# A change to a kernel

A Trainium2 kernel in raw Bass. Each change is traced through the code before it is run; then its result is given, and at the end why.

## The inputs

From the reference program:

~~~python
kernel_name = 'mk_adaln_d1_jaxref_r4_da4f79'
~~~

The reference program's inputs, by name, type and shape:

~~~text
L0_attn_x: float32 [4, 512, 512]
L0_attn_W_qkv: float32 [1536, 512]
L0_attn_b_qkv: float32 [1536]
L0_attn_W_out: float32 [512, 512]
L0_attn_b_out: float32 [512]
L0_ffn_Wg: float32 [8, 512, 512]
L0_ffn_Wu: float32 [8, 512, 512]
L0_ffn_Wd: float32 [8, 512, 512]
L0_ffn_Ga: float32 [2, 512, 64]
L0_ffn_Gb: float32 [2, 64, 512]
L0_ffn_Ua: float32 [2, 512, 64]
L0_ffn_Ub: float32 [2, 64, 512]
L0_ffn_Da: float32 [2, 512, 64]
L0_ffn_Db: float32 [2, 64, 512]
L0_ffn_Wr: float32 [512, 8]
L0_ffn_temperature: float32 [1]
L0_c: float32 [4, 512]
L0_wmod: float32 [512, 3072]
~~~

## The kernel

This version passes the check below. Parts that the changes do not touch are left out, as marked.

~~~python
import concourse.bass as bass
from concourse import mybir
from contextlib import ExitStack
f32 = mybir.dt.float32
f32r = mybir.dt.float32r
bf16 = mybir.dt.bfloat16
ALU = mybir.AluOpType
ACT = mybir.ActivationFunctionType
AX = mybir.AxisListType
ds = bass.ds
P = 128
NB, S, D = 4, 512, 512
H, DK = 16, 32
NC = D // P
NT = S // P
HG = P // DK
NG = H // HG
NE, F, R, NL = 8, 512, 64, 2
NF = F // P
# ... lines 20 to 26 left out
GOLDEN_UPPER = 0.5
FROM_ONE = ("proj_read0", "proj_read1", "h_lo_done", "rope_done", "stk_in0", "stk_in1", "stk_in2", "stk_in3", "mneg_in", "mneg_done", "s_read",
            "p_ready", "pv_ready", "oz_read", "o_lo_done", "x2_stored", "h2_stored", "qk_lo_done",
# ... lines 30 to 36 stand in the diff
        NM = 3
        x_in = norm["x_in"]
        ROWS = (2, 5, 0, 1, 3, 4)
        wmod = sb("wmod_sb", [P, NM, NC, D])
        wraw = sb("wraw", [P, 2, 4 * D])
        cT = sb("cT", [P, NC, NB])
        scT = sb("scT", [P, NC, NB])
# ... lines 44 to 53 stand in the diff
        w_in = [sem(f"w_in{r}") for r in range(2)]
        mod_ready = sem("mod_ready")
        silu_c = sem("silu_c")
        row_read, turned = sem("row_read"), sem("turned")
        gate_pos, gate_mag, gate_row = (sem(n) for n in ("gate_pos", "gate_mag", "gate_row"))
        gate_out = sem("gate_out")
        lora_ready, lora_read = sem("lora_ready"), sem("lora_read")
        delta_out = [sem("delta_out0"), sem("delta_out1")]
        split_hi, split_lo, brow_hi, wr_hi = sem("split_hi"), sem("split_lo"), sem("brow_hi"), sem("wr_hi")
        with nc.Block() as block:
            @block.sync
            def _(sp):
# ... lines 66 to 78 left out
                sp.dma_start(lora_a[:, :, :, :], dram["lora_a"]).then_inc(lora_in, 16)
                sp.dma_start(lora_b[:, :, :, :], dram["lora_b"]).then_inc(lora_in, 16)
                row_in(2)
                chunk_in(0)
                chunk_in(1)
                sp.dma_start(keep["x"][:, :, :], dram["x"][0].rearrange("(t p) d -> p t d", p=P)).then_inc(x_in, 16)
                row_in(3)
# ... lines 86 to 97 stand in the diff
                      .then_inc(delta_out[n % 2], 16)
                for semaphore in one.values():
                    sp.sem_inc(semaphore, 1)
                sp.wait_ge(gate_out, 16)
                sp.wait_ge(tab_in, 16 * 8)
                for half in delta_out:
                    sp.wait_ge(half, 16 * NL * 3 // 2)
# ... lines 105 to 111 left out
                    nc.gpsimd.tensor_tensor(keep["wout_lo"][:, c, :], wraw[:, c % 2, 3 * D:4 * D],
                                            keep["wout_hi"][:, c, :].bitcast(f32), ALU.subtract).then_inc(split_lo, 1)
            @block.tensor
            def _(pe):
                def mod_row(n):
# ... lines 117 to 121 left out
                    elif n == 5:
                        pe.wait_ge(row_read, 1)
                    for kc in range(NC):
                        last = nc.tensor.matmul(ps[0:NB, 5 + n % 3, :], scT[:, kc, :], wmod[:, n % NM, kc, :],
                                                start=(kc == 0), stop=(kc == NC - 1))
                    last.then_inc(mod_ready, 1)
                def mod_turn(n):
                    pe.wait_ge(row_read, n - 1)
                    if n == 2:
# ... lines 131 to 137 stand in the diff
                mod_row(0)
                mod_row(1)
                pe.wait_ge(lora_in, 32)
                for n in range(NL * 3):
# ... lines 142 to 153 left out
            def _(act):
                act.wait_ge(c_in, 16)
                nc.scalar.activation(scT[:, :, :], cT[:, :, :], ACT.Silu).then_inc(silu_c, 1)
                for c in range(NC):
                    act.wait_ge(w_in[c % 2], 16 * (c // 2 + 1))
# ... lines 159 to 165 stand in the diff
                  .then_inc(norm["sd_done"], 1)
            @block.vector
            def _(dve):
                nc.vector.memset(keep["stk"][KHL:KMAX, :, 1, :, :].bitcast(f32), 1.0)
                nc.vector.memset(keep["eps"][:, :], EPS).then_inc(norm["eps_set"], 1)
                nc.vector.memset(keep["ones"][:, :], 1.0)
                nc.vector.memset(keep["ones_row"][:, :].bitcast(f32), 1.0)
                nc.vector.memset(keep["wr_hl"][:, :, :].bitcast(f32), 0.0).then_inc(wr_hi, 1)
                for q in range(2):
# ... lines 175 to 189 stand in the diff
                    if n >= 2:
                        dve.wait_ge(delta_out[n % 2], 16 * (n // 2))
                    for t in range(NF):
                        k = n * NF + t
                        dve.wait_ge(lora_ready, k + 1)
                        if m < 2:
                            dst = delta[:, n % 2, :, t * P:(t + 1) * P]
                            src = ps[:, k % 4, :].rearrange("p (t f) -> p t f", t=NF)
                        else:
                            dst, src = delta[:, n % 2, t, :], ps[:, k % 4, :]
                        nc.vector.tensor_copy(dst, src).then_inc(lora_read, 1)
                    if n < 4:
                        row = n + 2
                        dve.wait_ge(mod_ready, row + 1)
                        if n < 2:
# ... lines 205 to 211 stand in the diff
                            nc.vector.bn_stats(keep["stats"][:, t, :], keep["x"][:, t, :]).then_inc(norm["bn_done"], 1)
                        dve.wait_ge(norm["bn_done"], NT)
                        for t in range(NT):
                            nc.vector.bn_aggr(keep["mv"][:, t, :], keep["stats"][:, t, :]).then_inc(norm["mv_done"], 1)
                nq = NC * NB
                dve.wait_ge(turned, 4)
                for q in range(4):
                    nc.vector.tensor_scalar(keep["modT"][:, q * nq:(q + 1) * nq], ps[:, 4, q * nq:(q + 1) * nq],
# ... lines 220 to 226 stand in the diff
                nc.vector.reciprocal(keep["rstd"][:, :], keep["sd"][:, :]).then_inc(norm["rstd_done"], 1)
                dve.wait_ge(wr_hi, 2)
                nc.vector.tensor_tensor(keep["wr_hl"][:, :, NE:2 * NE], wr, keep["wr_hl"][:, :, 0:NE].bitcast(f32), ALU.subtract)
                dve.wait_ge(norm["rstd_done"], 1)
                for t in range(NT):
                    nc.vector.tensor_scalar(keep["x"][:, t, :], keep["x"][:, t, :], keep["mv"][:, t, 0:1], keep["rstd"][:, t:t + 1],
                                            ALU.subtract, ALU.mult).then_inc(norm["xn_done"], 1)
S_UNITS = [[(3, 0)], [(2, 0), (0, 384)], [(1, 0)]]
ST_UNITS = [[(0, 0)], [(1, 0), (3, 384)], [(2, 0)]]
PCOL = {0: 0, 1: 512, 3: 896, 2: 1024}
PW = 1280
NU = 3 * H
# ... lines 239 to 241 left out
QK = lambda g: ("qk", (2 * g, 2 * g + 1))
MT = lambda g: ("max", (g,))
FOUR = range(NT)
U_FIRST = bank_uses(("norm", FOUR), QK(0), ("v", FOUR), QK(1), MT(0))
# ... lines 246 to 252 stand in the diff
        wqkv_hi, wqkv_lo, wout_hi, wout_lo = (keep[n] for n in ("wqkv_hi", "wqkv_lo", "wout_hi", "wout_lo"))
        stk, modT, lg = keep["stk"], keep["modT"], keep["lg"]
# ... lines 255 to 257 left out
        h_hi = sb("h_hi", [P, NC, S], f32r)
        h_lo = sb("h_lo", [P, NC, S], f32r)
        probs = sb("probs", [P, HG, PW])
        v = sb("v", [P, NT, D])
        o_hi = sb("o_hi", [P, NG, S], f32r)
        o_lo = sb("o_lo", [P, NG, S], f32r)
# ... lines 264 to 273 stand in the diff
        spare = sb("spare", [1, 1])
        mx = sb("mx", [P, HG, NT])
        mneg_hi = sb("mneg_hi", [HG * NT, P], f32r)
        mneg_lo = sb("mneg_lo", [HG * NT, P], f32r)
        ps = ctx.enter_context(nc.psum_tensor("ps_att", [P, 8, 512], f32))
        BS, BST, BP, BO, BZ = 0, 2, 4, 6, 7
        xn2 = probs[:, :, :].rearrange("p a b -> p (a b)")[:, 0:NT * D].rearrange("p (t d) -> p t d", t=NT)
        x_in, ga_in = norm["x_in"], sem("ga_in")
# ... lines 282 to 284 left out
        proj_ready = sem("proj_ready")
        proj_read = [one["proj_read0"], one["proj_read1"]]
        rot_done, sin_done, cos_done, rope_done = sem("rot_done"), sem("sin_done"), sem("cos_done"), one["rope_done"]
        qk_hi_done, qk_lo_done = sem("qk_hi_done"), one["qk_lo_done"]
        stk_in = [one[f"stk_in{j}"] for j in range(HG)]
        s_ready, s_read, st_ready, p_ready = sem("s_ready"), one["s_read"], sem("st_ready"), one["p_ready"]
        mneg_done, mneg_in, pv_ready, oz_read = (one[n] for n in ("mneg_done", "mneg_in", "pv_ready", "oz_read"))
        zinv_done, o_done, o_hi_done, o_lo_done = sem("zinv_done"), sem("o_done"), sem("o_hi_done"), one["o_lo_done"]
        x2_done, x2_stored, h2_stored = sem("x2_done"), one["x2_stored"], one["h2_stored"]
        lg_part, fold_base, fold_done = sem("lg_part"), sem("fold_base"), sem("fold_done")
# ... lines 295 to 302 left out
            def taken(self, eng, *key):
                past(eng, proj_read[self.bank(*key)], len(U_BATCH) // 2 * self.b + (self.base + self.table[key]) // 2 + 1)
            def free(self, eng, *key):
                past(eng, proj_read[self.bank(*key)], len(U_BATCH) // 2 * self.b + (self.base + self.table[key]) // 2)
            def read(self, *key):
                return proj_read[self.bank(*key)]
            def out(self, *key):
                return ps[:, BP + self.bank(*key), :]
        assert len(U_BATCH) % 2 == 0
        first_uses = Uses(U_FIRST, 0, 0)
        uses_of = lambda b, more: Uses(U_BATCH if more else U_LAST, b)
        def norm_number(b, second, more=True):
            return 2 * b + (2 if second and more else 1)
# ... lines 316 to 321 left out
        def carry():
            nc.vector.memset(spare[:, :], 0.0)
        with nc.Block() as block:
            @block.sync
            def _(sp):
# ... lines 327 to 340 left out
                def batch(b, more):
# ... lines 342 to 353 left out
                    if not more:
                        uses.full(sp, "qk", 2 * NG - 1)
                        past(sp, h2_stored, 32 * (NB - 1))
                        for t in range(NB - 1):
# ... lines 358 to 363 stand in the diff
                    if more:
                        n = norm_number(b, True)
                        sp.wait_ge(h_hi_done, NC * n + NC)
                        sp.dma_start(dram["h2"][0, ds(b, 1)].rearrange("o p n -> p (o n)"),
                                     o_hi[:, :, :].bitcast(f32).rearrange("p c s -> p (c s)")).then_inc(h2_stored, 16)
                        past(sp, h_lo_done, NC * n + NC)
                        sp.dma_start(dram["h2"][1, ds(b, 1)].rearrange("o p n -> p (o n)"),
                                     o_lo[:, :, :].bitcast(f32).rearrange("p c s -> p (c s)")).then_inc(h2_stored, 16)
# ... lines 372 to 426 left out
            def _(act):
                def deviation(n):
                    act.wait_ge(mv_done, NT * n + NT)
                    nc.scalar.activation(sd[:, :], mv[:, :, 1], ACT.Sqrt, bias=eps[:, 0:1]).then_inc(sd_done, 1)
# ... lines 431 to 434 left out
                def add_bias(b, r, uses):
                    uses.full(act, "qk", r)
                    m = NG * (r % 2) + r // 2 % NG
                    past(act, qk_lo_done, 2 * NG * b + max(r - 1, 0))
                    nc.scalar.activation(rt[:, r % 2, :], uses.out("qk", r), ACT.Identity,
                                         bias=keep["bias"][:, m:m + 1]).then_inc(uses.read("qk", r), 1)
# ... lines 441 to 457 left out
                def exps(b, g, j):
                    if j == 0:
                        past(act, pv_ready, NG * b + g)
                    for n, unit in enumerate(ST_UNITS):
                        k = NU // NG * g + 3 * j + n
                        act.wait_ge(st_ready, NU * b + k + 1)
                        c0 = PCOL[unit[0][0]]
                        w = sum(S - t * P for t, _ in unit)
                        nc.scalar.activation(probs[:, j, c0:c0 + w], ps[:, BST + k % 2, 0:w], ACT.Exp, scale=SCALE)\
                          .then_inc(p_ready, 1)
                def o_high(b, g):
# ... lines 469 to 471 left out
                    nc.scalar.activation(o_hi[:, g, :], ofull[:, :], ACT.Copy).then_inc(o_hi_done, 1)
                def batch(b, more):
                    uses = uses_of(b, more)
# ... lines 475 to 507 stand in the diff
                    o_high(b, NG - 1)
                    if more:
# ... lines 510 to 524 left out
            def _(dve):
                def statistics(t):
                    nc.vector.bn_stats(stats[:, t, :], x[:, t, :]).then_inc(bn_done, 1)
                def aggregate(n):
                    dve.wait_ge(bn_done, NT * n + NT)
                    carry()
                    for t in range(NT):
                        nc.vector.bn_aggr(mv[:, t, :], stats[:, t, :]).then_inc(mv_done, 1)
                def normalise(n, out):
                    dve.wait_ge(sd_done, n + 1)
                    nc.vector.reciprocal(rstd[:, :], sd[:, :]).then_inc(rstd_done, 1)
                    dve.wait_ge(rstd_done, n + 1)
                    for t in range(NT):
                        nc.vector.tensor_scalar(out[:, t, :], x[:, t, :], mv[:, t, 0:1], rstd[:, t:t + 1],
                                                ALU.subtract, ALU.mult).then_inc(xn_done, 1)
# ... lines 540 to 543 left out
                def first_norm_out(n, b, uses, chunks=FOUR):
                    for c in chunks:
                        uses.full(dve, "norm", c)
                        modulate(n, c, uses.out("norm", c), b, SA, CA, max(c - 1, 0) if uses is first_uses
                                 else NC * n + c - 1).then_inc(uses.read("norm", c), 1)
                def second_norm_out(n, b):
# ... lines 550 to 576 stand in the diff
                                            mneg_hi[:, :].bitcast(f32), ALU.subtract).then_inc(uses.read("max", g), 1)
                def finish(b, g):
                    past(dve, pv_ready, NG * b + g + 1)
                    past(dve, oz_read, NG * b + g)
                    nc.vector.reciprocal(zinv[:, :], ps[:, BZ, :]).then_inc(zinv_done, 1)
                    dve.wait_ge(zinv_done, NG * b + g + 1)
                    past(dve, o_lo_done, NG * b + g)
                    nc.vector.tensor_tensor(ofull[:, :], ps[:, BO, :], zinv[:, :], ALU.mult).then_inc(oz_read, 1)
                    past(dve, oz_read, NG * b + g + 1)
                    nc.vector.tensor_scalar(ofull[:, :], ofull[:, :], keep["bias"][:, 2 * NG + g:2 * NG + g + 1], None,
                                            ALU.add).then_inc(o_done, 1)
                def batch(b, more):
                    uses = uses_of(b, more)
                    for g in range(NG):
                        qk_here = g < 2 or more
                        max_here = g < NG - 1 or more
                        if g == 2 and more:
# ... lines 594 to 621 stand in the diff
                    dve.wait_ge(x_in, 32 * b + (48 if more else 32))
                    for t in range(NT):
# ... lines 624 to 637 left out
                    nc.vector.tensor_copy(lgp[:, :, :], uses.out("lg", 0)[:, 0:NT * 2 * NE].rearrange("p (t e) -> p t e", t=NT))\
                      .then_inc(uses.read("lg", 0), 1)
                    uses.taken(dve, "lg", 0)
                    nc.vector.tensor_tensor(lg[:, ds(b * NT * NE, NT * NE)].rearrange("p (t e) -> p t e", t=NT),
# ... lines 642 to 651 stand in the diff
            def _(pe):
                def transposes(n, xn, uses, chunks=FOUR):
                    pe.wait_ge(xn_done, NT * n + NT)
                    for c in chunks:
                        uses.free(pe, "norm", c)
                        for t in range(NT):
                            last = nc.tensor.transpose(uses.out("norm", c)[:, t * P:(t + 1) * P], xn[:, t, c * P:(c + 1) * P],
                                                       keep["ident"][:, :])
                        last.then_inc(proj_ready, 1)
                def transposes2(n):
                    for t in range(NT):
                        pe.wait_ge(xn_done, NT * n + t + 1)
                        for c in range(NC):
                            last = nc.tensor.transpose(ps[:, c, t * P:(t + 1) * P], xn2[:, t, c * P:(c + 1) * P],
# ... lines 666 to 676 stand in the diff
                    past(pe, h_lo_done, NC * n + c + 1)
                def qk_chunk(r, c, uses, n=None):
                    o = (NG * (r % 2) + r // 2 % NG) * P
                    out = uses.out("qk", r)
                    if c == 0:
                        uses.free(pe, "qk", r)
                    if n is not None:
                        chunk_split(n, c)
                    nc.tensor.matmul(out, wqkv_hi[:, c, o:o + P], h_hi[:, c, :], start=(c == 0), stop=False)
                    nc.tensor.matmul(out, wqkv_hi[:, c, o:o + P], h_lo[:, c, :], start=False, stop=False)
                    last = nc.tensor.matmul(out, wqkv_lo[:, c, o:o + P], h_hi[:, c, :], start=False, stop=(c == NC - 1))
                    if c == NC - 1:
                        last.then_inc(proj_ready, 1)
                def qk_tile(r, uses, n=None):
                    for c in range(NC):
                        qk_chunk(r, c, uses, n)
# ... lines 693 to 727 left out
                def weighted(b, g, bk):
# ... lines 729 to 731 left out
                    for t in range(NT):
                        for j in range(HG):
                            h = HG * g + j
                            lhs = v[:, t, h * DK:(h + 1) * DK] if bk == BO else keep["ones"][:, :]
                            last = nc.tensor.matmul(ps[j * DK:(j + 1) * DK, bk, t * P:S], lhs,
                                                    probs[:, j, PCOL[t]:PCOL[t] + S - t * P],
                                                    start=(t == 0), stop=(t == NT - 1))
                    if bk == BZ:
                        last.then_inc(pv_ready, 1)
                def batch(b, more):
                    uses = uses_of(b, more)
# ... lines 743 to 756 stand in the diff
                            for n in range(3):
                                scores(b, g + 1, HG - 1, n)
                        if g == 1 and more:
                            transposes(norm_number(b, False), x, uses, (0, 1))
# ... lines 761 to 763 left out
                        weighted(b, g, BZ)
                        if g == 1 and more:
# ... lines 766 to 782 stand in the diff
                    for c in range(NC):
                        chunk_split(n, c)
                        for m, part in enumerate(second_norm(more)):
                            last = nc.tensor.matmul(uses.out("lgt", 0), keep["wr_hl"][:, c, :], part[:, c, :],
                                                    start=(c == 0 and m == 0), stop=(c == NC - 1 and m == 1))
                    last.then_inc(proj_ready, 1)
                    uses.taken(pe, "lgt", 0)
                    uses.free(pe, "lg", 0)
                    for t in range(NT):
                        last = nc.tensor.matmul(uses.out("lg", 0)[:, t * 2 * NE:(t + 1) * 2 * NE], lgt[:, t * P:(t + 1) * P],
                                                keep["ident"][0:2 * NE, 0:2 * NE], start=True, stop=True)
                    last.then_inc(proj_ready, 1)
                transposes(0, x, first_uses)
                qk_tile(0, first_uses, 0)
# ... lines 797 to 817 stand in the diff
        mid = sb("mid", [P, 2, S])
        down = sb("down", [P, 2, D])
        gb = sb("gb", [P, NB * D])
        rw = sb("rw", [P, NB * NT, NE])
        ps = ctx.enter_context(nc.psum_tensor("ps_exp", [P, 8, 512], f32))
# ... lines 823 to 831 stand in the diff
        d_ready, d_read, acc_done = one["d_ready"], one["d_read"], one["acc_done"]
        r_act, r_dve, t_in, y_out = sem("r_act"), sem("r_dve"), sem("t_in"), sem("y_out")
        RN = N * NE
        ra, rb, rc, rd, re_, rank = (
            down[:, :, :].rearrange("p a b -> p (a b)")[:, n * RN:(n + 1) * RN] for n in range(6))
        R_Z, R_DIST = 2, 6
        r_sum = sb("r_sum", [P, 4, N])
        temp = sb("temp", [P, 2])
# ... lines 840 to 854 stand in the diff
                for k, (m, t) in enumerate(ORDER):
                    piece_in(1, k, dram["wfold"][(3 + m) * NF + t])
                with sp.Fori(NL, NE) as e:
# ... lines 858 to 903 left out
            def _(act):
                def split_high(e, k):
                    m, t = ORDER[k]
                    r = k % NRAW
                    act.wait_ge(raw_in[r], 16 * (NW // NRAW) * e + 16 * (k // NRAW + 1))
                    nc.scalar.activation(w_hi[:, m, t, :], raw[:, r, :], ACT.Copy).then_inc(w_hi_done, 1)
                def expert(e, more):
# ... lines 911 to 925 left out
                    if more:
                        for k in range(NW):
                            m, t = ORDER[k]
                            if m == 0:
                                act.wait_ge(u_ready, N * e + NF * (NB - 1) + t + 1)
# ... lines 931 to 942 stand in the diff
                expert(NE - 1, False)
            @block.vector
# ... lines 945 to 1022 left out
                    def three(out, parts):
                        for n, (l_hi, l_lo, r_hi, r_lo) in enumerate(parts):
                            nc.tensor.matmul(out, l_hi, r_hi, start=(n == 0), stop=False)
                            nc.tensor.matmul(out, l_hi, r_lo, start=False, stop=False)
                            last = nc.tensor.matmul(out, l_lo, r_hi, start=False, stop=(n == len(parts) - 1))
                        return last
# ... lines 1029 to 1062 left out
def adaln_block(nc, dram, out):
    with ExitStack() as top:
        lg = top.enter_context(nc.sbuf_tensor("lg", [P, NB * NT * NE], f32))
# ... lines 1066 to 1071 stand in the diff
            keep = {"lg": lg, "h2_hi": h2_hi, "h2_lo": h2_lo}
            for part, h2 in (("hi", h2_hi), ("lo", h2_lo)):
                keep["wqkv_" + part] = h2[:, 0:NB - 1].rearrange("p b c s -> p (b c s)").rearrange("p (c n) -> p c n", c=NC)
                keep["wout_" + part] = h2[:, NB - 1]
            for name, shape, dt in (
# ... lines 1077 to 1079 left out
                    ("modT", [P, 4 * NC * NB], f32), ("cos", [P, S], f32), ("sin", [P, S], f32), ("ident", [P, P], f32),
                    ("identb", [P, P], bf16), ("maskS", [P, P], bf16), ("maskT", [P, P], bf16),
                    ("bias", [P, 3 * NG], f32), ("ones", [P, DK], f32), ("ones_row", [1, P], f32r),
# ... lines 1083 to 1091 stand in the diff
    import concourse.bacc as bacc
    from concourse.bass_utils import run_bass_kernel_spmd as run
    a = {k.replace("L0_", ""): np.asarray(v) for k, v in inputs.items()}
# ... lines 1095 to 1123 left out
    data["rank"] = np.tile((NE - np.arange(NE)).astype(np.float32), (P, NB * NT))
    nc = bacc.Bacc("TRN2", target_bir_lowering=False, num_devices=1)
    arrays, dram = {}, {}
# ... lines 1127 to 1129 left out
        dram[name] = nc.dram_tensor("in_" + name, value.shape, mybir.dt.from_np(value.dtype), kind="ExternalInput").ap()
    for name, shape in (("gates", (2, NB, D)), ("delta", (NL * 3 * NF, P, D)), ("x2", (NB, P, NT * D)), ("h2", (2, NB, P, NC * S)),
                        ("wfold", (NL * 3 * NF, P, D))):
        dram[name] = nc.dram_tensor(name + "_scratch", shape, f32, kind="Internal").ap()
# ... lines 1134 to 1137 left out
~~~

## The check

Each version is built for the chip and then run in the instruction-level simulator with its race detector on. The run must end, and the outputs must be finite and agree with the reference within bounds. A version can fail by a data race, a semaphore race, a deadlock, NaN or inf, wrong values, a read of memory that it has not written, or a refusal by the build. The simulator fills memory that was never written with NaN and refuses most reads of bytes that still belong to an earlier tile. The race detector takes semaphore waits and drains, with what follows from them, as order. Queue order serves between TensorE's matmuls and transposes, except in the row-tile case below; on another engine it does not order a compute instruction's write after an earlier compute instruction's read, whatever the distance. It also counts as data races, when nothing orders them, two engines on one PSUM bank and 32-partition quadrant, reads included; two matmuls from different row tiles of one tiling mode into one bank and quadrant; and two Pool instructions in which different Q7 cores both read or both write the same 16 partitions, the cores being counted from each operand's start partition. A wait on an engine's compute instruction covers its earlier compute instructions. Most reads of SBUF or PSUM bytes last written under another tensor's name are refused, padding included.

## Change 1, to the kernel above

~~~diff
--- before.py
+++ after.py
@@ -30,7 +30,7 @@
             "mid_done", "d_ready", "acc_done", "ht_done", "mid_lo_done", "silu_done", "d_read")
 def past(eng, semaphore, n):
     eng.wait_ge(semaphore, n + 1)
-def prepare_block(nc, dram, keep, one, norm):
+def prepare_block(nc, dram, keep, one, norm, raw):
     with ExitStack() as ctx:
         sb = lambda n, s, d=f32: ctx.enter_context(nc.sbuf_tensor(n, s, d))
         sem = lambda n: ctx.enter_context(nc.semaphore(n))
@@ -44,10 +44,9 @@
         lora_a = sb("lora_a", [R, NL, 3, D])
         lora_b = sb("lora_b", [R, NL, 3, D])
         delta = sb("delta", [P, 2, NF, D])
-        mrow = sb("mrow", [NB, 2, D])
-        gpos, gmag = mrow[:, 0], mrow[:, 1]
-        grow = sb("grow", [NB, 2, D])
-        brow = sb("brow", [1, D])
+        mrow = [sb("mrow0", [NB, D])[:, :], raw[0:NB, 3]]
+        gpos, gmag = mrow
+        grow, brow = raw[0:NB, 0:2], raw[0:1, 2]
         ps = ctx.enter_context(nc.psum_tensor("ps_prep", [P, 8, 512], f32))
         c_in, lora_in, tab_in, ident_in = (sem(n) for n in ("c_in", "lora_in", "tab_in", "ident_in"))
         wmod_in = [sem(f"wmod_in{r}") for r in range(NM)]
@@ -86,12 +85,12 @@
                 row_in(4)
                 for name in ("cos", "sin", "identb", "maskS", "maskT", "bias", "wr"):
                     sp.dma_start(keep[name][:, :], dram[name]).then_inc(tab_in, 16)
-                sp.dma_start(brow[:, :], dram["bout"]).then_inc(tab_in, 16)
+                sp.dma_start(brow, dram["bout"]).then_inc(tab_in, 16)
                 chunk_in(2)
                 row_in(5)
                 chunk_in(3)
                 sp.wait_ge(gate_row, 2)
-                sp.dma_start(dram["gates"].rearrange("g b d -> b g d"), grow[:, :, :]).then_inc(gate_out, 16)
+                sp.dma_start(dram["gates"].rearrange("g b d -> b g d"), grow).then_inc(gate_out, 16)
                 for n in range(NL * 3):
                     sp.wait_ge(lora_read, NF * (n + 1))
                     sp.dma_start(dram["delta"][n * NF:(n + 1) * NF].rearrange("t p f -> p t f"), delta[:, n % 2])\
@@ -131,7 +130,7 @@
                         pe.wait_ge(ident_in, 16)
                     for dc in range(NC):
                         o = ((n - 2) * NC + dc) * NB
-                        last = nc.tensor.matmul(ps[:, 4, o:o + NB], mrow[:, n % 2, dc * P:(dc + 1) * P],
+                        last = nc.tensor.matmul(ps[:, 4, o:o + NB], mrow[n % 2][:, dc * P:(dc + 1) * P],
                                                 keep["ident"][0:NB, 0:NB], start=True, stop=True)
                     last.then_inc(turned, 1)
                 pe.wait_ge(silu_c, 1)
@@ -159,7 +158,7 @@
                     nc.scalar.activation(keep["wqkv_hi"][:, c, :], wraw[:, c % 2, 0:3 * D], ACT.Copy).then_inc(split_hi, 1)
                     nc.scalar.activation(keep["wout_hi"][:, c, :], wraw[:, c % 2, 3 * D:4 * D], ACT.Copy).then_inc(split_hi, 1)
                 act.wait_ge(tab_in, 16 * 8)
-                nc.scalar.activation(keep["bout_hi"][:, :], brow[:, :], ACT.Copy).then_inc(brow_hi, 1)
+                nc.scalar.activation(keep["bout_hi"][:, :], brow, ACT.Copy).then_inc(brow_hi, 1)
                 act.wait_ge(norm["mv_done"], NT)
                 act.wait_ge(norm["eps_set"], 1)
                 nc.scalar.activation(keep["sd"][:, :], keep["mv"][:, :, 1], ACT.Sqrt, bias=keep["eps"][:, 0:1])\
@@ -175,15 +174,15 @@
                     dve.wait_ge(mod_ready, 1 + q)
                     if q:
                         dve.wait_ge(gate_row, q)
-                    nc.vector.tensor_scalar(gpos[:, :], ps[0:NB, 5 + q, :], 0.0, 2.0, ALU.is_ge, ALU.mult).then_inc(gate_pos, 1)
-                    nc.vector.tensor_copy(gmag[:, :], ps[0:NB, 5 + q, :]).then_inc(gate_mag, 1)
+                    nc.vector.tensor_scalar(gpos, ps[0:NB, 5 + q, :], 0.0, 2.0, ALU.is_ge, ALU.mult).then_inc(gate_pos, 1)
+                    nc.vector.tensor_copy(gmag, ps[0:NB, 5 + q, :]).then_inc(gate_mag, 1)
                     dve.wait_ge(gate_mag, 3 * q + 1)
-                    nc.vector.scalar_tensor_tensor(gmag[:, :], gmag[:, :], -1.0, gmag[:, :], ALU.mult, ALU.max).then_inc(gate_mag, 1)
+                    nc.vector.scalar_tensor_tensor(gmag, gmag, -1.0, gmag, ALU.mult, ALU.max).then_inc(gate_mag, 1)
                     dve.wait_ge(gate_mag, 3 * q + 2)
-                    nc.vector.tensor_scalar(gmag[:, :], gmag[:, :], 0.25, None, ALU.max).then_inc(gate_mag, 1)
+                    nc.vector.tensor_scalar(gmag, gmag, 0.25, None, ALU.max).then_inc(gate_mag, 1)
                     dve.wait_ge(gate_mag, 3 * q + 3)
                     dve.wait_ge(gate_pos, q + 1)
-                    nc.vector.scalar_tensor_tensor(grow[:, q, :], gpos[:, :], -1.0, gmag[:, :], ALU.add, ALU.mult)\
+                    nc.vector.scalar_tensor_tensor(raw[0:NB, q, :], gpos, -1.0, gmag, ALU.add, ALU.mult)\
                       .then_inc(gate_row, 1)
                 for n in range(NL * 3):
                     e, m = n // 3, n % 3
@@ -205,7 +204,7 @@
                             dve.wait_ge(gate_row, 2)
                         else:
                             dve.wait_ge(turned, n - 1)
-                        nc.vector.tensor_copy(mrow[:, row % 2, :], ps[0:NB, 5 + row % 3, :]).then_inc(row_read, 1)
+                        nc.vector.tensor_copy(mrow[row % 2], ps[0:NB, 5 + row % 3, :]).then_inc(row_read, 1)
                     if n == 2:
                         dve.wait_ge(x_in, 16)
                         for t in range(NT):
@@ -220,7 +219,7 @@
                                             1.0 if q in (CA, CB) else 0.0, None, ALU.add)
                 wr = keep["wr"][:, :].rearrange("p (c e) -> p c e", c=NC)
                 dve.wait_ge(brow_hi, 1)
-                nc.vector.tensor_tensor(keep["bout_lo"][:, :], brow[:, :], keep["bout_hi"][:, :].bitcast(f32), ALU.subtract)
+                nc.vector.tensor_tensor(keep["bout_lo"][:, :], brow, keep["bout_hi"][:, :].bitcast(f32), ALU.subtract)
                 dve.wait_ge(wr_hi, 1)
                 nc.vector.tensor_copy(keep["wr_hl"][:, :, 0:NE], wr).then_inc(wr_hi, 1)
                 dve.wait_ge(norm["sd_done"], 1)
@@ -246,7 +245,9 @@
 U_BATCH = bank_uses(QK(2), MT(1), QK(3), ("norm", (0, 1)), MT(2), ("norm", (2, 3)), QK(4), MT(3), QK(5), MT(4),
                     ("v", FOUR), ("out", FOUR), ("lgt", (0,)), ("lg", (0,)))
 U_LAST = bank_uses(QK(2), MT(1), QK(3), MT(2), MT(3), ("out", FOUR), ("lgt", (0,)), ("lg", (0,)))
-def attend_block(nc, dram, keep, one, norm, h_in):
+ORDER = [(m, t) for t in range(NF) for m in (0, 1)] + [(2, t) for t in range(NF)]
+NRAW = 4
+def attend_block(nc, dram, keep, one, norm, h_in, raw, raw_in):
     with ExitStack() as ctx:
         sb = lambda n, s, d=f32: ctx.enter_context(nc.sbuf_tensor(n, s, d))
         sem = lambda n: ctx.enter_context(nc.semaphore(n))
@@ -264,10 +265,7 @@
         qk = sb("qk", [P, 4, S], f32r)
         ht = sb("ht", [P, 2, S])
         rt = sb("rt", [P, 2, S])
-        rrot = sb("rrot", [P, S])
-        rcos = sb("rcos", [P, S])
-        zinv = sb("zinv", [P, S])
-        ofull = sb("ofull", [P, S])
+        rrot, rcos, zinv, ofull = (raw[:, k] for k in range(4))
         proj = rt
         lgt = sb("lgt", [2 * NE, S])
         lgp = sb("lgp", [P, NT, 2 * NE])
@@ -358,6 +356,13 @@
                             for part, h2 in enumerate((keep["h2_hi"], keep["h2_lo"])):
                                 sp.dma_start(h2[:, t].rearrange("p c s -> p (c s)").bitcast(f32), dram["h2"][part, t])\
                                   .then_inc(h_in[t], 16)
+                        sp.wait_ge(fold_done, 16 * NB)
+                        for k, (m, t) in enumerate(ORDER[:NRAW]):
+                            if k == 0:
+                                past(sp, rope_done, 2 * NG * NB)
+                            elif k == 2:
+                                past(sp, o_lo_done, NG * NB)
+                            sp.dma_start(raw[:, k, :], dram["wfold"][m * NF + t]).then_inc(raw_in[k], 16)
                     sp.wait_ge(x2_done, NT * b + NT)
                     sp.dma_start(dram["x2"][ds(b, 1)].rearrange("o p n -> p (o n)"), x[:, :, :].rearrange("p t d -> p (t d)"))\
                       .then_inc(x2_stored, 16)
@@ -475,33 +480,29 @@
                     next_norm = lambda c: h_high(norm_number(b, False), h_hi, lambda c: uses.taken(act, "norm", c), (c, c + 1))
                     for g in range(NG):
                         qk_here = g < 2 or more
-                        if g == 1 and more:
-                            deviation(norm_number(b, False))
-                        late = g == 2
                         exps(b, g, 0)
-                        if late and more:
+                        if g == 2 and more:
                             next_norm(2)
-                        if qk_here and not late:
+                        exps(b, g, 1)
+                        if qk_here and g != 2:
                             add_bias(b, 2 * g + 4, uses)
-                        exps(b, g, 1)
-                        if qk_here and not late:
-                            add_bias(b, 2 * g + 5, uses)
                         if g:
                             o_high(b, g - 1)
-                        if qk_here and late:
-                            add_bias(b, 2 * g + 4, uses)
                         exps(b, g, 2)
-                        if qk_here and late:
-                            add_bias(b, 2 * g + 5, uses)
                         if qk_here:
+                            add_bias(b, 2 * g + (4 if g == 2 else 5), uses)
                             qk_high(b, 2 * g + 4)
                         exps(b, g, 3)
+                        if qk_here and g == 2:
+                            add_bias(b, 2 * g + 5, uses)
                         if qk_here:
                             qk_high(b, 2 * g + 5)
                         if g == 1 and more:
                             next_norm(0)
                         if g < NG - 1 or more:
                             max_high(b, g + 1, uses)
+                        if g == 0 and more:
+                            deviation(norm_number(b, False))
                     if more:
                         values(uses, 0)
                         values(uses, 1)
@@ -550,27 +551,29 @@
                     for c in range(NC):
                         dve.wait_ge(lnt_ready, NC * b + c + 1)
                         modulate(n, c, ps[:, c, :], b, SB, CB, NC * n + c - 1).then_inc(ht_done, 1)
-                def rotate(b, r, uses):
-                    past(dve, rope_done, 2 * NG * b + r)
-                    uses.taken(dve, "qk", r)
-                    carry()
-                    nc.vector.stream_shuffle(rrot[:, :], rt[:, r % 2, :], [(i + DK // 2) % DK for i in range(DK)])\
-                      .then_inc(rot_done, 1)
-                    dve.wait_ge(rot_done, 2 * NG * b + r + 1)
-                    nc.vector.tensor_tensor(rrot[:, :], rrot[:, :], keep["sin"][:, :], ALU.mult).then_inc(sin_done, 1)
-                    dve.wait_ge(sin_done, 2 * NG * b + r + 1)
-                    dve.wait_ge(cos_done, 2 * NG * b + r + 1)
-                    nc.vector.tensor_tensor(rt[:, r % 2, :], rrot[:, :], rcos[:, :], ALU.add).then_inc(rope_done, 1)
-                def maxima(b, g, j):
-                    if j == 0:
+                def rotate(b, r, uses, part):
+                    if part == 0:
+                        past(dve, rope_done, 2 * NG * b + r)
+                        uses.taken(dve, "qk", r)
+                        carry()
+                        nc.vector.stream_shuffle(rrot[:, :], rt[:, r % 2, :], [(i + DK // 2) % DK for i in range(DK)])\
+                          .then_inc(rot_done, 1)
+                    elif part == 1:
+                        dve.wait_ge(rot_done, 2 * NG * b + r + 1)
+                        nc.vector.tensor_tensor(rrot[:, :], rrot[:, :], keep["sin"][:, :], ALU.mult).then_inc(sin_done, 1)
+                    else:
+                        dve.wait_ge(sin_done, 2 * NG * b + r + 1)
+                        dve.wait_ge(cos_done, 2 * NG * b + r + 1)
+                        nc.vector.tensor_tensor(rt[:, r % 2, :], rrot[:, :], rcos[:, :], ALU.add).then_inc(rope_done, 1)
+                def maxima(b, g, j, n):
+                    if j == 0 and n == 0:
                         past(dve, mneg_done, NG * b + g)
-                    for n, unit in enumerate(S_UNITS):
-                        k = NU // NG * g + 3 * j + n
-                        dve.wait_ge(s_ready, NU * b + k + 1)
-                        for t, c0 in unit:
-                            last = nc.vector.tensor_reduce(mx[:, j, t:t + 1], ps[:, BS + k % 2, c0:c0 + (t + 1) * P],
-                                                           AX.X, ALU.max, negate=True)
-                        last.then_inc(s_read, 1)
+                    k = NU // NG * g + 3 * j + n
+                    dve.wait_ge(s_ready, NU * b + k + 1)
+                    for t, c0 in S_UNITS[n]:
+                        last = nc.vector.tensor_reduce(mx[:, j, t:t + 1], ps[:, BS + k % 2, c0:c0 + (t + 1) * P],
+                                                       AX.X, ALU.max, negate=True)
+                    last.then_inc(s_read, 1)
                 def max_low(b, g, uses):
                     past(dve, mneg_done, NG * b + g + 1)
                     nc.vector.tensor_tensor(mneg_lo[:, :], uses.out("max", g)[0:HG * NT, 0:P],
@@ -594,28 +597,25 @@
                             first_norm_out(norm_number(b, False), b + 1, uses, (2, 3))
                         if g:
                             finish(b, g - 1)
+                        for j in range(HG):
+                            turn = 2 * g + 3 + j
+                            for n in range(3):
+                                if qk_here and j in (1, 2):
+                                    rotate(b, turn, uses, n)
+                                if max_here:
+                                    maxima(b, g + 1, j, n)
+                            if g == 0 and more:
+                                if j == 0:
+                                    dve.wait_ge(x_in, 32 * b + 32)
+                                statistics(j)
+                            elif g == 1 and more and j == 2:
+                                normalise(norm_number(b, False), x)
+                        if g == 1 and more:
+                            first_norm_out(norm_number(b, False), b + 1, uses, (0, 1))
+                        if g == 0 and more:
+                            aggregate(norm_number(b, False))
                         if max_here:
-                            maxima(b, g + 1, 0)
-                        if qk_here:
-                            rotate(b, 2 * g + 4, uses)
-                        if max_here:
-                            maxima(b, g + 1, 1)
-                        if qk_here:
-                            rotate(b, 2 * g + 5, uses)
-                        if max_here:
-                            maxima(b, g + 1, 2)
-                        if g == 1 and more:
-                            normalise(norm_number(b, False), x)
-                        if max_here:
-                            maxima(b, g + 1, 3)
-                            if g == 1 and more:
-                                first_norm_out(norm_number(b, False), b + 1, uses, (0, 1))
                             max_low(b, g + 1, uses)
-                        if g == 0 and more:
-                            dve.wait_ge(x_in, 32 * b + 32)
-                            for t in range(NT):
-                                statistics(t)
-                            aggregate(norm_number(b, False))
                     finish(b, NG - 1)
                     past(dve, qk_lo_done, 2 * NG * b + (12 if more else 8))
                     dve.wait_ge(ga_in, 16 * b + 16)
@@ -642,10 +642,14 @@
                                             lgp[:, :, 0:NE], lgp[:, :, NE:2 * NE], ALU.add).then_inc(lg_part, 1)
                     dve.wait_ge(lg_part, b + 1)
                 first_norm_out(0, 0, first_uses)
-                for r in range(4):
-                    rotate(0, r, first_uses)
+                for r in range(3):
+                    for part in range(3):
+                        rotate(0, r, first_uses, part)
                 for j in range(HG):
-                    maxima(0, 0, j)
+                    for n in range(3):
+                        if j == 1:
+                            rotate(0, 3, first_uses, n)
+                        maxima(0, 0, j, n)
                 max_low(0, 0, first_uses)
                 each_batch(dve, batch)
             @block.tensor
@@ -666,11 +670,11 @@
                                                        keep["ident"][:, :])
                             if t == NT - 1:
                                 last.then_inc(lnt_ready, 1)
-                def three(out, parts, close=True):
+                def three(out, parts):
                     for n, (l_hi, l_lo, r_hi, r_lo) in enumerate(parts):
                         nc.tensor.matmul(out, l_hi, r_hi, start=(n == 0), stop=False)
                         nc.tensor.matmul(out, l_hi, r_lo, start=False, stop=False)
-                        last = nc.tensor.matmul(out, l_lo, r_hi, start=False, stop=(close and n == len(parts) - 1))
+                        last = nc.tensor.matmul(out, l_lo, r_hi, start=False, stop=(n == len(parts) - 1))
                     return last
                 def chunk_split(n, c):
                     pe.wait_ge(h_hi_done, NC * n + c + 1)
@@ -743,14 +747,13 @@
                     for g in range(NG):
                         qk_here = g < 2 or more
                         max_here = g < NG - 1 or more
-                        late = 1 if g == 2 else 0
-                        CHUNKS = ((0, 1), (2,), (3,))
+                        late = 3 if g == 2 else 0
                         for j in range(HG):
                             for n in range(3):
                                 scores_t(b, g, j, n)
-                                if qk_here and j - late in (0, 1):
-                                    for c in CHUNKS[n]:
-                                        qk_chunk(2 * g + 4 + j - late, c, uses, norm_number(b, False) if g == 2 and j == late else None)
+                                c = 3 * j + n - late
+                                if qk_here and 0 <= c < 2 * NC:
+                                    qk_chunk(2 * g + 4 + c // NC, c % NC, uses, norm_number(b, False) if g == 2 and c < NC else None)
                                 if max_here and j:
                                     scores(b, g + 1, j - 1, n)
                         if max_here:
@@ -766,17 +769,29 @@
                             transposes(norm_number(b, False), x, uses, (2, 3))
                     if more:
                         values(uses)
+                    def project(t, groups):
+                        tok = slice(t * P, (t + 1) * P)
+                        out = uses.out("out", t)
+                        for g in groups:
+                            nc.tensor.matmul(out, o_hi[:, g, tok], wout_hi[:, g, :], start=(g == 0), stop=False)
+                            nc.tensor.matmul(out, o_hi[:, g, tok], wout_lo[:, g, :], start=False, stop=False)
+                            nc.tensor.matmul(out, o_lo[:, g, tok], wout_hi[:, g, :], start=False, stop=False)
+                            if g == NG - 1:
+                                nc.tensor.matmul(out, keep["ones_row"][:, :], keep["bout_hi"][:, :], start=False, stop=False)
+                                nc.tensor.matmul(out, keep["ones_row"][:, :], keep["bout_lo"][:, :], start=False, stop=True)\
+                                  .then_inc(proj_ready, 1)
+                    pe.wait_ge(o_hi_done, NG * b + NG - 1)
+                    past(pe, o_lo_done, NG * b + NG - 1)
+                    for t in (0, 1):
+                        uses.free(pe, "out", t)
+                        project(t, range(NG - 1))
                     pe.wait_ge(o_hi_done, NG * b + NG)
                     past(pe, o_lo_done, NG * b + NG)
-                    for t in range(NT):
-                        tok = slice(t * P, (t + 1) * P)
+                    for t in (0, 1):
+                        project(t, (NG - 1,))
+                    for t in (2, 3):
                         uses.free(pe, "out", t)
-                        out = uses.out("out", t)
-                        three(out, [(o_hi[:, g, tok], o_lo[:, g, tok], wout_hi[:, g, :], wout_lo[:, g, :]) for g in range(NG)],
-                              close=False)
-                        nc.tensor.matmul(out, keep["ones_row"][:, :], keep["bout_hi"][:, :], start=False, stop=False)
-                        nc.tensor.matmul(out, keep["ones_row"][:, :], keep["bout_lo"][:, :], start=False, stop=True)\
-                          .then_inc(proj_ready, 1)
+                        project(t, range(NG))
                     n = norm_number(b, True, more)
                     transposes2(n)
                     uses.free(pe, "lgt", 0)
@@ -797,21 +812,20 @@
                 qk_tile(1, first_uses)
                 values(first_uses)
                 qk_tile(2, first_uses)
-                qk_tile(3, first_uses)
                 for j in range(HG):
                     for n in range(3):
                         scores(0, 0, j, n)
+                        if 3 * j + n < NC:
+                            qk_chunk(3, 3 * j + n, first_uses)
                 max_transpose(0, 0, first_uses)
                 each_batch(pe, batch)
-def experts_block(nc, dram, lg, h_hi, h_lo, one, h_in, out):
+def experts_block(nc, dram, lg, h_hi, h_lo, one, h_in, raw, raw_in, out):
     with ExitStack() as ctx:
         sb = lambda n, s, d=f32: ctx.enter_context(nc.sbuf_tensor(n, s, d))
         sem = lambda n: ctx.enter_context(nc.semaphore(n))
         acc = sb("acc", [P, NB * NT, D])
         w_hi = sb("w_hi", [P, 3, NF, D], f32r)
         w_lo = sb("w_lo", [P, 3, NF, D], f32r)
-        NRAW = 4
-        raw = sb("raw", [P, NRAW, D])
         mid_hi = sb("mid_hi", [P, 2, NF, S], f32r)
         mid_lo = sb("mid_lo", [P, 2, NF, S], f32r)
         sg = sb("sg", [P, 2, S])
@@ -823,9 +837,7 @@
         BG, BU, BD = 0, 2, 4
         N = NB * NT
         NW = 3 * NF
-        ORDER = [(m, t) for t in range(NF) for m in (0, 1)] + [(2, t) for t in range(NF)]
         x2_in, gb_in = sem("x2_in"), sem("gb_in")
-        raw_in = [sem(f"raw_in{k}") for k in range(NRAW)]
         w_hi_done, w_lo_done = sem("w_hi_done"), sem("w_lo_done")
         g_ready, u_ready, silu_done, mid_done = sem("g_ready"), sem("u_ready"), one["silu_done"], one["mid_done"]
         mid_hi_done, mid_lo_done = sem("mid_hi_done"), one["mid_lo_done"]
@@ -840,15 +852,16 @@
         with nc.Block() as block:
             @block.sync
             def _(sp):
-                def piece_in(e, k, src, first=False):
-                    if not first:
-                        sp.wait_ge(w_hi_done, NW * e + k - NRAW + 1)
-                        sp.wait_ge(w_lo_done, NW * e + k - NRAW + 1)
+                def piece_in(e, k, src):
+                    sp.wait_ge(w_hi_done, NW * e + k - NRAW + 1)
+                    sp.wait_ge(w_lo_done, NW * e + k - NRAW + 1)
                     sp.dma_start(raw[:, k % NRAW, :], src).then_inc(raw_in[k % NRAW], 16)
-                sp.dma_start(temp[:, 0:1], dram["temperature"]).then_inc(t_in, 16)
-                sp.dma_start(rank[:, :], dram["rank"]).then_inc(t_in, 16)
                 for k, (m, t) in enumerate(ORDER):
-                    piece_in(0, k, dram["wfold"][m * NF + t], first=k < NRAW)
+                    if k == NRAW:
+                        sp.dma_start(temp[:, 0:1], dram["temperature"]).then_inc(t_in, 16)
+                        sp.dma_start(rank[:, :], dram["rank"]).then_inc(t_in, 16)
+                    if k >= NRAW:
+                        piece_in(0, k, dram["wfold"][m * NF + t])
                 sp.dma_start(gb[:, :], dram["gates"][1].rearrange("b d -> (b d)").partition_broadcast(P)).then_inc(gb_in, 16)
                 for t in range(NB):
                     sp.dma_start(acc[:, t * NT:(t + 1) * NT, :].rearrange("p t d -> p (t d)"), dram["x2"][t]).then_inc(x2_in, 16)
@@ -931,12 +944,14 @@
                             elif m == 2 and t == 0:
                                 past(act, d_ready, N * (e + 1))
                             split_high(e + 1, k)
+                for k in range(NRAW):
+                    split_high(0, k)
                 act.wait_ge(r_dve, R_Z)
                 nc.scalar.activation(ra[:, :], ra[:, :], ACT.Exp, scale=-1.0).then_inc(r_act, 1)
                 act.wait_ge(r_dve, R_DIST)
                 nc.scalar.activation(rb[:, :], rd[:, :], ACT.Exp, scale=-1.0 / 0.1).then_inc(r_act, 1)
                 nc.scalar.activation(rc[:, :], rd[:, :], ACT.Exp, scale=-1.0 / 0.3).then_inc(r_act, 1)
-                for k in range(NW):
+                for k in range(NRAW, NW):
                     split_high(0, k)
                 with act.Fori(0, NE - 1) as e:
                     expert(e, True)
@@ -1066,6 +1081,8 @@
         one = {n: top.enter_context(nc.semaphore(n)) for n in FROM_ONE}
         h2_hi, h2_lo = (top.enter_context(nc.sbuf_tensor(n, [P, NB, NC, S], f32r)) for n in ("h2_hi", "h2_lo"))
         h_in = [top.enter_context(nc.semaphore(f"h_in{t}")) for t in range(NB - 1)]
+        raw = top.enter_context(nc.sbuf_tensor("raw", [P, NRAW, D], f32))
+        raw_in = [top.enter_context(nc.semaphore(f"raw_in{k}")) for k in range(NRAW)]
         norm = {n: top.enter_context(nc.semaphore(n))
                 for n in ("x_in", "eps_set", "bn_done", "mv_done", "sd_done", "rstd_done", "xn_done")}
         with ExitStack() as ctx:
@@ -1083,9 +1100,9 @@
                     ("bout_hi", [1, D], f32r), ("bout_lo", [1, D], f32r),
                     ("wr", [P, NC * NE], f32), ("wr_hl", [P, NC, P], f32r)):
                 keep[name] = ctx.enter_context(nc.sbuf_tensor(name, shape, dt))
-            prepare_block(nc, dram, keep, one, norm)
-            attend_block(nc, dram, keep, one, norm, h_in)
-        experts_block(nc, dram, lg, h2_hi, h2_lo, one, h_in, out)
+            prepare_block(nc, dram, keep, one, norm, raw)
+            attend_block(nc, dram, keep, one, norm, h_in, raw, raw_in)
+        experts_block(nc, dram, lg, h2_hi, h2_lo, one, h_in, raw, raw_in, out)
 def kernel(**inputs):
     import numpy as np
     import ml_dtypes
~~~

### Trace

1. Hunks in order.
 - `prepare_block` takes `raw` ([128, 4, 512] f32). `mrow[1]`/`gmag`, `grow` and `brow` become slots 3, 0:2 and 2 of it.
 - Globals `ORDER` and `NRAW`. In `attend_block`, `rrot`, `rcos`, `zinv` and `ofull` become slots 0 to 3.
 - Sync in the last batch loads four expert pieces into `raw` after `fold_done`, `rope_done` and `o_lo_done`.
 - ScalarE: `add_bias` and `deviation` move.
 - VectorE: `rotate` splits in three parts between single `maxima` units. `statistics` moves into the j loop, and `aggregate` goes before `max_low`.
 - TensorE: one `qk_chunk` per score unit, tile 3 among the first scores, and `project` in two portions.
 - Experts: the first four loads disappear, and ScalarE splits them before the router.
 - `raw` and `raw_in` are allocated at the top.

2. Space. Prepare loses 2 KiB of `mrow`, 4 of `grow` and 2 of `brow`: 8. Attend loses four 2 KiB buffers: 8. Experts loses its own 8 KiB `raw`. The top gains 4*512*4 = 8192 bytes, so no phase grows.

3. Do prepare's pieces of `raw` overlap? `grow` is slots 0 and 1 on partitions 0 to 3, `brow` is slot 2 on partition 0, `gmag` is slot 3 on partitions 0 to 3. They are disjoint. Operands start at partition 0 as before, and `mrow[n % 2][:, dc*P:...]` has the old shape. `grow` is written at `raw[0:NB, q, :]` for q = 0, 1; the DMA waits `gate_row` 2, and sync later waits `gate_out` 16. `brow` is read by ScalarE after `tab_in` 128, and by VectorE after `brow_hi`. Every reader uses the name `raw`, so no foreign-name read arises.

4. Attend slots. The shuffle writes all of slot 0 before use, the reciprocal all of slot 2, the multiply all of slot 3. The writer of slot 1 is on left-out lines; `cos_done` precedes its reader. Whole partitions are written, so prepare's residue is not read.

5. Can the early expert loads land on live bytes? Rotations total 4 first, 8 in each of three batches, and 4 in the last: 32. `past(sp, rope_done, 2 * NG * NB)` waits for 33, with the initial 1. The last `rope_done` instruction is the final reader of slots 0 and 1. `o_lo_done` gives 16 plus 1, and `past(..., NG * NB)` waits for 17. `o_done` follows the zinv read, `o_high` gives `o_hi_done`, and the low part (left out) needs `o_hi` to subtract; slots 2 and 3 are then free. The loads read `wfold` after `fold_done` 64; the increments are left out, and the printed line takes 16 per batch.

6. Does this stall sync ahead of something those waits need? The next printed line is `sp.wait_ge(x2_done, ...)`, which needs the whole output projection and hence `o_lo` itself. The preceding h2 loads were already there, so nothing printed is held up.

7. Experts. `raw_in[k]` holds 16 for k = 0..3, and `split_high(0, k)` waits 16*(0+1). Piece 4 waits `w_hi_done` ≥ 1, piece 11 waits ≥ 8. The temperature and rank loads come at k == 4 before any `piece_in`, with no wait ahead of them. ScalarE's first four splits wait only on loaded data, so the router cannot be locked out by them. The sequence 0..3 then 4..11 keeps the count monotone.

8. Rotate and maxima, group g ≠ 2. Turn 2g+3+j gives 2g+4 at j = 1 and 2g+5 at j = 2. TensorE finishes tile 2g+4 at c = 3 (j=1, n=0) and 2g+5 at c = 7 (j=2, n=1). VectorE reads score units 0..2 without a rotation. Unit 3's maximum waits for part 0, so for `add_bias(2g+4)`, which follows `exps(b,g,1)`. Those exps need score-T units 3..5; TensorE reaches them with only units 0 and 1 of S issued after j = 1's first two trips. No cycle there. `add_bias(2g+5)` follows exps 2. Unit 8 of score-T needs S unit 4 issued, which needs S unit 2 read: done at j = 0. `qk_high(2g+4)` needs part 2, behind the maximum of unit 4, already issued. Exps 3 can then run.

9. Group 2. `late = 3` puts tile 8 at j=1 n=0 through j=2 n=0, tile 9 at j=2 n=1 through j=3 n=1. Chunk 2 at j=1 n=2 waits for `next_norm(2)`, placed after `exps(b,g,0)` and needing nothing later from TensorE. `add_bias(8)` follows exps 2: TensorE issues S(1,1) and score-T(2,2) without part 0 of the rotation. `add_bias(9)` follows exps 3. Score-T(3,2) comes after S(2,1), unit 7, which needs unit 5 read, after tile 8's part 2. That needs only tile 8's bias, so it closes. `chunk_split` runs for c < 4 only, as tile 9 reuses split chunks.

10. Does splitting `rotate` lose an order? Part 0 waits the previous `rope_done`, part 1 waits `rot_done`, part 2 waits `sin_done` and `cos_done`. The Trainium skill says VectorE's drain does not make a read-after-write safe; these semaphores do. Maxima touch only `mx` and the S banks, and `mneg_done` is still waited before the first write.

11. First trips. TensorE issues S units 0..3 with tile 3's chunks 0..3. Unit 2 waits for unit 0 read, which VectorE does after three rotations; tile 2 is complete before. Rotation 3 comes at j = 1, after unit 2 is read, by which time units 3 and chunk 3 can issue. `add_bias(3)` needs the low part of tile 1 already, so tiles 0 and 1 do not depend on tile 3.

12. Norm moves. `aggregate` now precedes `max_low`; `max_high` needs the transposed maxima and not the statistics. `deviation` follows it and waits `mv_done`, and the next use of `sd` is `normalise` in g = 1. In-place `normalise` waits `sd_done`, hence all bn reads. `statistics(0)` waits `x_in` 32b+32 earlier than before; the sync lines issuing that load are left out, so its position cannot be checked.

13. Projection. `out` 0 and 1 are uses 20 and 21 (7 and 8 in the last batch), thus different banks of the pair. Each bank's `start` occurs once, at g = 0; the resumed call has start False, and no other matmul enters those banks between. The PSUM page's warning about a second `first_mm` in one bank is not met. Waits of 4b+3 cover groups 0..2, then 4b+4. `uses.free("out", 0)` waits for a v read on ScalarE; final `o_high` needs only VectorE's finish, whose `pv_ready` was issued earlier. `proj_ready` still rises t = 0, 1, 2, 3. The sum gains no duplicate and loses no term.

14. Weighing. No printed line yields a fault. The riskiest new access is sync's write of `raw` during the last batch, closed by the two `past` waits of step 5. What remains is the unseen placement of the x load and the `fold_done` count. The version is expected to pass.

Verdict before the run: it passes the check (chance of passing: 82 in 100).

### Result

The version passed the check.

## Why change 1 passed

A near version failed with a semaphore race:

~~~text
SemaphoreRace: SP (I-621) waits for semaphore $180 fold_done >= 32, which can be met by Pool (I-674) (incremented it to 16), Pool (I-674) (incremented it to 32) and also by Pool (I-674) (incremented it to 48), Pool (I-824) (incremented it to 64): on hardware the wait may pass after either.
~~~

From that version to this one:

~~~diff
--- before.py
+++ after.py
@@ -357,5 +357,5 @@
                                 sp.dma_start(h2[:, t].rearrange("p c s -> p (c s)").bitcast(f32), dram["h2"][part, t])\
                                   .then_inc(h_in[t], 16)
-                        sp.wait_ge(fold_done, 16 * NB // NL)
+                        sp.wait_ge(fold_done, 16 * NB)
                         for k, (m, t) in enumerate(ORDER[:NRAW]):
                             if k == 0:
~~~

The easiest break is the four expert loads moved into the last batch, where SP reads `dram["wfold"][m * NF + t]` and writes `raw`. `sp.wait_ge(fold_done, 16 * NB)` guards the read.

With NB = 4 it asks for 64, the top count that the near version's message prints: Pool I-674 reaches 16, 32 and 48, and I-824 reaches 64. Every increment must have landed, so no other mix can meet it.

The near version asked for `16 * NB // NL`, that is 32. The message says this can be met by the first two increments and also by the later ones. The DMA page gives the chip's reason: a DMA's 16 engines post their increments separately, so with DMAs in flight on one semaphore, parts of later ones can fill the count while an earlier one is still landing. That these increments are DMA completions is likely, since the Pool lines are left out.

The write into `raw` is guarded separately. `past(sp, rope_done, 2 * NG * NB)` waits for 33, after all 32 rotations, the last readers of `rrot` and `rcos`. `past(sp, o_lo_done, NG * NB)` waits for 17, after `zinv` and `ofull`. Piece 4 onward still waits on both splits.

The trace in hindsight. The forecast was right. Step 5 decided it: 32 rotations, 33 and 17 for the two `past` waits, and 64 for `fold_done` all recount. It treated 64 only as a count and did not ask whether a smaller mix of increments could meet the wait, which is what the near version shows.

Step 13 is false in "`uses.free("out", 0)` waits for a v read on ScalarE" for the last batch: `U_LAST` has no v, and use 7 follows use 5, the maxima of group 2.

Step 6 never argues that `fold_done` can reach 64 at that point. The pass settles that it does, and that the unseen x load mentioned in step 12 causes no deadlock in the simulator. Steps 4, 5 and 12 rested partly on left-out lines.

To carry over. When a load is moved ahead of the end of an accumulating series on one DMA semaphore, check that its wait counts every increment that is ordered neither after the wait nor after the increments it counts, and that every last reader of the reused buffer is waited for too.
